# A change to a kernel

A Trainium2 kernel in raw Bass. Each change is traced through the code before it is run; then its result is given, and at the end why.

## The inputs

From the reference program:

~~~python
kernel_name = 'mk_adaln_attn_ffn_d1_seqx_r8_1f92c8'
~~~

The reference program's inputs, by name, type and shape:

~~~text
x: float32 [4, 256, 256]
cond_2048: float32 [4, 256]
L0_cond_W_ih: float32 [256, 768]
L0_cond_W_hh: float32 [256, 768]
L0_cond_b_ih: float32 [768]
L0_cond_b_hh: float32 [768]
L0_attn_w_gate: float32 [1408, 256]
L0_attn_norm_gate: float32 [256]
L0_attn_w_down: float32 [256, 704]
L0_attn_norm_down: float32 [704]
L0_ffn_gate_w: float32 [16, 256]
L0_ffn_w13: float32 [16, 352, 256]
L0_ffn_w2: float32 [16, 256, 176]
L0_ffn_sw13: float32 [704, 256]
L0_ffn_sw2: float32 [256, 352]
~~~

## The kernel

This version passes the check below. Parts that the changes do not touch are left out, as marked.

~~~python
from collections import namedtuple
from contextlib import ExitStack
import concourse.bass as bass
from concourse import mybir
F32 = mybir.dt.float32
F32R = mybir.dt.float32r
F16 = mybir.dt.float16
BF16 = mybir.dt.bfloat16
ALU = mybir.AluOpType
ACT = mybir.ActivationFunctionType
X = mybir.AxisListType.X
P = 128
D = 256
NC = D // P
NB = 4
T = 256
STEPS = P // NB
TILES = T // STEPS
FF = 704
FC = 6
UNITS = ((0, 256), (256, 256), (512, 192))
E, TOPK, EI = 16, 6, 176
ROWS = E * EI
SI = 2 * EI
NF = (ROWS + SI + P - 1) // P
NSH = NF - ROWS // P
ORDER = [*range(ROWS // P, NF), *range(ROWS // P)]
BLOCK = 2 * P
BLOCKS = TILES // 2
RING = 16
WIDTH = 512 // (RING * NC * NB)
KK = 4
HALO = NB * (KK - 1)
WS = 256.0
MAGIC = 12582912.0
EPS_NORM, EPS_Q, QMAX = 1e-8, 1e-5, 127.0
Tile = namedtuple("Tile", "ht stat amax mag q qt unit sg gt v sq mx k2 mag2 q2 q2t q2c down x1 x1t conv halo")
FIRST = Tile(6, 7, 8, 10, 11, 12, (13, 16, 19), 1, 1, 2, 3, 4, 23, 25, 26, 27, 28, (29, 30), 30, 31, (36, 37, 38, 39), 40)
CLOSE = Tile(0, 0, 1, 3, 4, 5, (6, 8, 10), 0, 0, 1, 2, 3, 13, 15, 16, 17, 17, (18, 19), 19, 20, (21, 22, 23, 24), 25)
WIDE = Tile(1, 2, 3, 5, 6, 7, (8, 11, 14), 1, 1, 2, 3, 4, 18, 20, 21, 22, 23, (24, 25), 25, 26, (27, 28, 29, 30), 31)
LAST = Tile(2, 2, 3, 7, 7, 8, (9, 12, 15), 0, 0, 1, 1, 2, 17, 22, 22, 24, 24, (26, 26), 26, 28, (29, 30, 31, 32), 33)
TILE_AT = [FIRST] + [CLOSE if n % 2 else WIDE for n in range(1, TILES - 1)] + [LAST]
R_LOG, R_DIFF, R_SIG, R_EXP, R_SUM, R_P, R_TOP, R_SIX, R_REP, R_SEL, R_C, R_CT = 0, 0, 1, 2, 3, 4, 5, 6, 7, 8, 9, 11
BLOCK_AT = [STEPS * (2 * B + 2) + TILE_AT[2 * B + 1].halo + 1 for B in range(BLOCKS)]
NR = NF - NSH
CHUNKS = BLOCKS * NF
WR, WR_AFTER = 4, 3
PACE, FAT, FAT_EVERY, TAIL_PACE, STREAM = 1900, 6144, 0, 2048, 1536
WARM, READY = 11, 6
def attn_columns(t):
    cols = 0
    for n in range(TILES):
        w, s = TILE_AT[n], t - STEPS * (n + 1)
        cols += 512 * ((s == w.ht) + (s == w.x1t)) + 256 * (s == w.qt) + 768 * (s == w.q2t) + FC // 2 * D * sum(s == d for d in w.down)
        cols += sum(4 * size for u, (_, size) in enumerate(UNITS) if s == w.unit[u])
    return cols
def attn_vector(t):
# ... lines 58 to 71 left out
Piece = namedtuple("Piece", "kind chunk part")
PIECES = [("w13", f) for f in (*range(13, NF), *range(13))] + [("w2", p) for p in (11, 12, *range(11))]
PREP = len(PIECES)
OVER_FIRST, OVER_PROJECTION, OVER_GATES = PIECES.index(("w13", 0)), PIECES.index(("w13", 5)), NF
GI_AT = 3
Q_ABS, Q_SUM, Q_RED, Q_CLIP, Q_INV, Q_DIV, Q_TERN = 0, 12, 13, 14, 15, 16, 17
QUANT = range(Q_TERN + 18)
# ... lines 79 to 90 left out
PREP_AT = prep_slots()
PREP_END = PREP_AT[-1][0]
def prep_done(k, engine):
    return sum(by == engine for _, by in PREP_AT[:2 * k + 2])
def expert_plan():
    never = 10 ** 6
    pe, at = {}, {name: {} for name in ("u", "o", "w", "sig", "t", "t2", "a", "split", "lo", "result")}
    done = lambda name, c, t: c < 0 or at[name].get(c, never) < t
    gu = [Piece("gu", c, part) for c in range(CHUNKS) for part in range(12)]
    outs = [Piece("o", c, part) for c in range(CHUNKS) for part in range(3)]
    routed = [c for c in range(CHUNKS) if c % NF >= NSH]
    queue = {name: [c for c in range(CHUNKS) if name not in ("w", "a") or c % NF >= NSH] for name in ("w", "sig", "t", "t2", "a", "split", "lo")}
    is_fat = lambda t: FAT_EVERY and t < T and (t - BLOCK_AT[0]) % FAT_EVERY == FAT_EVERY // 2
    t, credit = BLOCK_AT[0] + 1, 0
    while outs:
        todo = pe.setdefault(t, [])
        credit += (FAT if is_fat(t) else PACE if t < T else TAIL_PACE) - attn_columns(t)
        while True:
            o, g = outs[0] if outs else None, gu[0] if gu else None
            if o and not (done("split", o.chunk, t) and (o.part < 2 or done("lo", o.chunk, t - (t < T)))):
                o = None
            if o and o.chunk % NF == 0 and o.part == 0 and not done("result", o.chunk // NF - 1, t):
                o = None
# ... lines 114 to 121 left out
            (outs if pick.kind == "o" else gu).pop(0)
            todo.append(pick)
            if pick.kind == "gu" and pick.part == 11:
                at["u"][pick.chunk] = t
            if pick.kind == "o" and pick.part == 2:
                at["o"][pick.chunk] = t
                if pick.chunk % NF == NF - 1:
                    at["result"][pick.chunk // NF] = t
        credit = min(credit, 512)
        columns = attn_columns(t) + sum(256 if p.kind == "gu" else 512 for p in todo)
        if t < T and columns < STREAM:
            todo.append(Piece("fill", t, -(-(STREAM - columns) // 256)))
        for _ in range(2):
            c = queue["w"][0] if queue["w"] else None
            i = NR * (c // NF) + c % NF - NSH - WR if c is not None else 0
            if c is not None and t > BLOCK_AT[c // NF] + R_CT and (i < 0 or done("a", routed[i], t)):
                at["w"][queue["w"].pop(0)] = t
        scalar = 0 if t >= T else attn_scalar(t)
        for _ in range(2 - scalar):
            c = queue["split"][0] if queue["split"] else None
            if c is not None and done("t2" if c % NF < NSH else "a", c, t) and done("o", c - 2, t):
# ... lines 143 to 162 left out
LAG = 3
PE_AT, CHUNKS_AT = expert_plan()
SLOTS = max(CHUNKS_AT["result"]) + 1
GROUP = 2 * P
GROUPS = T * NB // GROUP
LOAD_AT = 20
# ... lines 169 to 171 left out
def adaln_kernel(nc, xT, xtok, w_ih, w_hh, condT, b_ih, b_hh, wgT, wdT, ng, nd, gwT, w13, w2, idf, idb, out):
    ctx = ExitStack()
    with ctx:
        def sb(name, shape, dt):
            return ctx.enter_context(nc.sbuf_tensor(name, shape, dt))
        def pb(name, shape, dt):
            return ctx.enter_context(nc.psum_tensor(name, shape, dt))
        def sem(name):
            return ctx.enter_context(nc.semaphore(name))
        whh_hi, whh_lo = sb("whh_hi", [P, NC, 768], F16), sb("whh_lo", [P, NC, 768], F16)
        tg, td = sb("tg", [P, NC, 2 * FF], BF16), sb("td", [P, FC, D], BF16)
        identf, identb = sb("identf", [P, P], F32), sb("identb", [P, P], BF16)
# ... lines 184 to 187 left out
        pw = sb("pw", [P, 32], F32)
        qp, qm = sb("qp", [P, 12], F32), sb("qm", [P, 2], F32)
        qc = sb("qc", [P, 3, 2], F32)
        gi = sb("gi", [P, 2, STEPS, 24], F32)
        bias = sb("bias", [P, 2, 6], F32)
        bsc = sb("bsc", [P, 2, 6], F32)
        tmpl = sb("tmpl", [P, 8, 2], F32)
        n_mul = sb("n_mul", [P, 8, 3], F32)
        n_sum = sb("n_sum", [P, 8, 3], F32)
        h_mul = sb("h_mul", [P, 8, 3], F32)
        steps = sb("steps", [P, RING, 25], F32)
        h16 = sb("h16", [P, 2, 24], F16)
        hist = sb("hist", [P, 2, NC, P], F32)
        hw, qb, qT = sb("hw", [P, D], F32), sb("qb", [P, D], BF16), sb("qT", [P, NC, P], BF16)
        junk = sb("junk", [P, D], F32)
        sg = sb("sg", [P, 256], F32)
        v = sb("v", [P, FF], F32)
        q2b, q2T = sb("q2b", [P, FF], BF16), sb("q2T", [P, FC, P], BF16)
        sm = sb("sm", [P, 24], F32)
# ... lines 207 to 212 left out
        wt = sb("wt", [P, WR, BLOCK], F32)
# ... lines 214 to 245 left out
        wdf = at("wdf", [P, 2, 768], F32, 6144)
        place[0] = base + 2 * w13_bytes + w2_bytes
        gis = at("gis", [P, T - 2 * STEPS, 24], F32, (T - 2 * STEPS) * 96)
        bR, bZ = pb("bR", [P, 512], F32), pb("bZ", [P, 512], F32)
        bN = pb("bN", [P, 512], F32)
        bA = pb("bA", [P, 512], F32)
        bM = [pb(f"bM{k}", [P, 512], F32) for k in range(3)]
        bO = pb("bO", [P, 512], F32)
        R = bR[:, 0:RING * 8].rearrange("p (s c b) -> p s c b", s=RING, c=NC)
        Z = bZ[:, 0:RING * 8].rearrange("p (s c b) -> p s c b", s=RING, c=NC)
        N = bN[:, 0:RING * 24].rearrange("p (s c b e) -> p s c b e", s=RING, c=NC, e=3)
        bA16 = bA[:, :].bitcast(BF16)
        gi_banks = (*bM, bO)
        gi_dram = nc.dram_tensor("gi_scratch", [TILES + 1, P, STEPS * 24], F32, kind="Internal").ap()
        c_dram = nc.dram_tensor("c_scratch", [BLOCKS, E, BLOCK], F32, kind="Internal").ap()
        names = """ld_bias ld_whh ld_x ld_const ld_quant x_split w_split x_hi w_hi gi_pe gi_ev gi_out gi_in0 gi_in1 gi_used
            setup zero banks_set x_low ld_w0 ld_w1 ld_x0 b_scaled pw_set whh_high h0_high whh_split
            r_ready n_ready z_ready r_done z_done n_summed n_done h_hi h_full h_lo hist_done
            q_abs q_pe q_step q_tern
            st_in0 st_in1 st_in2 prep_hi prep_lo_pool prep_lo_vector
            ht_pe sq_act hw_dve amax_dve k_pool mag_dve q_dve qT_pe qT_act
            gu_pe sg_act gt_dve v_dve sq2_act vw_pool max2_dve k2_pool mag2_dve q2_dve q2T_pe q2T_act
            down_pe x1_dve x1T_pe x1T_act conv_sum halo_act xhi_act xlo_pool
            xt_in0 xt_in1 sm_link r_link
            r_log r_max r_d r_sig r_e r_inv r_sum r_isum r_p r_m8 r_m8set r_rep r_chosen r_csum r_guard r_icsum r_c r_cT r_cT_act c_out
            m_g m_u w_in0 w_in1 w_in2 w_in3 m_sig m_t m_t2 m_a m_hi m_lo m_o y_done y_out""".split()
        S = {n: sem(n) for n in names}
        block = ctx.enter_context(nc.Block())
        def flat(ap):
            return ap.rearrange("p a b -> p (a b)")
        def program(gru, rest):
            for t in range(SLOTS):
                if t < T:
                    gru(t)
                rest(t)
        def tiles_at(t):
            return [(n, t - STEPS * (n + 1)) for n in range(TILES) if 0 <= t - STEPS * (n + 1) <= TILE_AT[n].halo]
        def blocks_at(t):
            return [(B, t - BLOCK_AT[B]) for B in range(BLOCKS) if 0 <= t - BLOCK_AT[B] <= R_CT]
# ... lines 285 to 288 left out
        def halves(c):
# ... lines 290 to 292 left out
            return [(first // EI, 0, cut), ((first + cut) // EI, cut, P)]
        def prep_halves(t, engine=None):
            return [divmod(i, 2) for i, (at, by) in enumerate(PREP_AT) if at == t and engine in (None, by)]
        def prep_wait(e, k):
# ... lines 297 to 305 left out
        def prep_views(k, half):
            kind, i = PIECES[k]
            if kind == "w13":
                return (stage[:, k % 3, 256 * half:256 * half + 256].rearrange("p (c f) -> p c f", c=NC), w13s[:, i, 0, half], w13s[:, i, 1, half])
            n = min(512, NF * D - 512 * i) // 2
            o = 512 * i + n * half
            return (stage[:, k % 3, n * half:n * half + n], flat(w2_hi[:, :, :])[:, o:o + n], flat(w2_lo[:, :, :])[:, o:o + n])
# ... lines 313 to 377 left out
        def _(e):
            e.wait_ge(S["zero"], 1)
            for bank in (bR, bZ, bN):
                mm = e.matmul(bank[:, :], zer[:, 0:P], zer[:, :], start=True, stop=True)
            mm.then_inc(S["banks_set"], 1)
            for _ in range(WARM):
                e.matmul(bA[:, :], zer[:, 0:P], zer[:, :], start=True, stop=True)
            def project(g, m6, terms=range(3 * NC)):
                q = 6 * g + m6
                for t in terms:
                    if g == 0 and m6 % 3 == 0 and t == 0:
                        e.wait_ge(S["x_hi"], 1)
                        e.wait_ge(S["w_hi"], 1 + m6 // 3)
                    if g == 0 and m6 == 0 and t == NC:
                        e.wait_ge(S["x_split"], 1)
                    if g == 0 and m6 % 3 == 0 and t == 2 * NC:
                        e.wait_ge(S["w_split"], 1 + m6 // 3)
                    if g > 0 and m6 == 0 and t == 0:
                        e.wait_ge(S["x_low"], NC * g)
                    if t == 0 and q > 3:
                        e.wait_ge(S["gi_ev"], q - 3)
                    (wt, xp), k = ((wh, xh), (wh, xl), (wl, xh))[t // NC], t % NC
                    mm = e.matmul(gi_banks[q % 4][:, 0:GROUP], wt[:, k, m6 * P:(m6 + 1) * P], xp[:, k, GROUP * g:GROUP * (g + 1)],
                                  start=(t == 0), stop=(t == 3 * NC - 1))
                    if t == 3 * NC - 1:
                        mm.then_inc(S["gi_pe"], 1)
            for m6 in range(6):
                project(0, m6)
            e.wait_ge(S["whh_split"], 1)
            def wide(sums, slot, c):
                o = NC * NB * slot + NB * c
                return sums[:, :].rearrange("p (w r) -> p w r", w=WIDTH)[:, :, o:o + NB]
            def gate(sums, slot, g, wts, part):
                for c in range(NC):
                    for k in range(NC):
                        for wt in wts:
                            mm = e.matmul(wide(sums, slot, c), wt[:, k, g * D + c * P:g * D + (c + 1) * P],
                                          h16[:, part, 12 * k + 2:12 * k + 12:3].rearrange("p (w b) -> p w b", w=1).broadcast_to([P, WIDTH, NB]),
                                          start=False, stop=False, skip_group_check=True)
                return mm
            def candidate(out_of, wt, parts):
                for c in range(NC):
                    for k in range(NC):
                        mm = e.matmul(out_of(c), wt[:, k, 2 * D + c * P:2 * D + (c + 1) * P],
                                      h16[:, parts, 12 * k + 2:12 * k + 12:3], start=False, stop=False, skip_group_check=True)
                return mm
            def gru(n):
                slot = n % RING
                e.wait_ge(S["h_hi"], n + 1)
                gate(bR, slot, 0, (whh_hi, whh_lo), 0)
                candidate(lambda c: N[:, slot, c, :, 0], whh_lo, 0)
                e.wait_ge(S["h_lo"], n + 1)
                gate(bR, slot, 0, (whh_hi,), 1).then_inc(S["r_ready"], 1)
                candidate(lambda c: N[:, slot, c, :, 0:2].rearrange("p b e -> p e b"), whh_hi, slice(0, 2)).then_inc(S["n_ready"], 1)
                gate(bZ, slot, 1, (whh_hi, whh_lo), 0)
                gate(bZ, slot, 1, (whh_hi,), 1).then_inc(S["z_ready"], 1)
            def attn(s, n):
                w_ = TILE_AT[n]
                if s == w_.ht:
                    e.wait_ge(S["hist_done"], 4 * n + 4)
                    if n > 0:
                        e.wait_ge(S["x1T_act"], n)
                    if n // 2 > 0:
                        e.wait_ge(S["r_d"], n // 2)
                    for c in range(NC):
                        mm = e.transpose(bA[:, c * P:(c + 1) * P], hist[:, n % 2, c, :], identf[:, :])
                    mm.then_inc(S["ht_pe"], 1)
                if s == w_.qt:
                    e.wait_ge(S["q_dve"], n + 1)
                    if n % 2 == 0 and n > 0:
                        e.wait_ge(S["r_cT_act"], n // 2)
                    for c in range(NC):
                        mm = e.transpose(bA16[:, c * P:(c + 1) * P], qb[:, c * P:(c + 1) * P], identb[:, :])
                    mm.then_inc(S["qT_pe"], 1)
                for u, (off, w) in enumerate(UNITS):
                    if s == w_.unit[u]:
                        if u == 0:
                            e.wait_ge(S["qT_act"], n + 1)
                            e.wait_ge(S["q_tern"], 6)
                        else:
                            e.wait_ge(S["v_dve"], 3 * n + u)
                        for g in range(2):
                            for k in range(NC):
                                mm = e.matmul(bA[:, 256 * g:256 * g + w], qT[:, k, :], tg[:, k, FF * g + off:FF * g + off + w],
                                              start=(k == 0), stop=(k == NC - 1))
                        mm.then_inc(S["gu_pe"], 1)
                if s == w_.q2t:
                    e.wait_ge(S["q2_dve"], n + 1)
                    for c in range(FC):
                        w = min(P, FF - c * P)
                        mm = e.transpose(bA16[0:w, c * P:(c + 1) * P], q2b[:, c * P:c * P + w], identb[:, :])
                    mm.then_inc(S["q2T_pe"], 1)
                for half, at in enumerate(w_.down):
                    if s == at:
                        e.wait_ge(S["q2T_act"], 2 * (n + 1))
                        for c in range(FC // 2 * half, FC // 2 * (half + 1)):
                            w = min(P, FF - c * P)
                            mm = e.matmul(bA[:, 0:D], q2T[0:w, c, :], td[0:w, c, :], start=(c == 0), stop=(c == FC - 1))
                        if half == 1:
                            mm.then_inc(S["down_pe"], 1)
                if s == w_.x1t:
                    e.wait_ge(S["x1_dve"], n + 1)
                    for c in range(NC):
                        mm = e.transpose(bA[:, c * P:(c + 1) * P], x1[:, n % 4, c * P:(c + 1) * P], identf[:, :])
                    mm.then_inc(S["x1T_pe"], 1)
            def router(q, B):
                if q == R_LOG:
                    e.wait_ge(S["x1T_act"], 2 * B + 2)
                    e.wait_ge(S["conv_sum"], KK * (2 * B + 2))
                    for t in range(2):
                        for c in range(NC):
                            mm = e.matmul(bA[:, t * E:(t + 1) * E], xc[:, B % 2, c, t * P:(t + 1) * P], gw[:, c, :],
                                          start=(c == 0), stop=(c == NC - 1))
                    mm.then_inc(S["r_log"], 1)
                if q == R_CT:
                    e.wait_ge(S["r_c"], B + 1)
                    if B < BLOCKS - 1:
                        e.wait_ge(S["hw_dve"], 2 * B + 3)
                    for t in range(2):
                        mm = e.transpose(bA[:, t * P:(t + 1) * P], cp[:, t, :], identf[:, :])
                    mm.then_inc(S["r_cT"], 1)
            def experts(piece):
                kind, c, part = piece
                B, j, f = c // NF, c % NF, ORDER[c % NF]
                if kind == "gu":
                    (g, i), xb = divmod(part, 6), B % 2
                    if j == 0 and part == 0:
                        e.wait_ge(S["xhi_act"], B + 1)
                    if j == 0 and part == 4:
                        e.wait_ge(S["xlo_pool"], NC * (B + 1))
                    if B == 0 and part == 0:
                        prep_wait(e, max(PIECES.index(("w13", i)) for i in ORDER[:j + 1]))
                    if part == 0 and c >= 3:
                        e.wait_ge(S["m_t2"], c - 2)
                    low, xp = ((0, xc_hi), (1, xc_hi), (0, xc_lo))[i // NC]
                    mm = e.matmul(bM[c % 3][:, 256 * g:256 * g + 256], w13s[:, f, low, g, i % NC, :], xp[:, xb, i % NC, :],
                                  start=(i == 0), stop=(i == 5))
                    if i == 5:
                        mm.then_inc(S["m_u" if g else "m_g"], 1)
                if kind == "fill":
                    bank, read = (bZ, "z_done") if c % 8 == 0 else (bR, "r_done")
                    e.wait_ge(S[read], c + 1)
                    for _ in range(part):
                        e.matmul(bank[:, 256:512], identb[:, :], whh_hi[:, 0, 0:256], start=False, stop=False, skip_group_check=True)
                if kind == "o":
                    if part == 0:
                        if j == 0 and B > 0:
                            e.wait_ge(S["y_done"], B)
                        if B == 0:
                            prep_wait(e, max(PIECES.index(("w2", i // 2)) for i in ORDER[:j + 1]))
                        e.wait_ge(S["m_hi"], c + 1)
                    if part == 2:
                        e.wait_ge(S["m_lo"], c + 1)
                    for t in range(2):
                        mm = e.matmul(bO[:, t * D:(t + 1) * D], (act_hi, act_hi, act_lo)[part][:, c % 2, t * P:(t + 1) * P],
                                      (w2_hi, w2_lo, w2_hi)[part][:, f, :],
                                      start=(j == 0 and t == 0 and part == 0), stop=(j == NF - 1 and part == 2),
                                      skip_group_check=True)
                    if part == 2:
                        mm.then_inc(S["m_o"], 1)
            def rest(t):
                if t == STEPS:
# ... lines 540 to 543 left out
                if t == Q_SUM:
                    e.wait_ge(S["q_abs"], 12)
                    e.wait_ge(S["setup"], 1)
                    e.matmul(bA[:, 0:12], ones[:, :], qp[:, :], start=True, stop=True).then_inc(S["q_pe"], 1)
                for B, q in blocks_at(t):
                    router(q, B)
# ... lines 550 to 557 left out
        def _(e):
            e.dma_start(whf[:, :, :], w_hh).then_inc(S["ld_whh"], 16)
            e.dma_start(bias[:, 0, :], b_ih).then_inc(S["ld_bias"], 16)
            e.dma_start(bias[:, 1, :], b_hh).then_inc(S["ld_bias"], 16)
            e.wait_ge(S["zero"], 3)
            e.activation(junk[:, 0:1], h_mul[:, 0, 0:1], ACT.Sigmoid)
            e.wait_ge(S["ld_x0"], 16)
            e.activation(xh[:, :, 0:GROUP], xf[:, :, 0:GROUP], ACT.Copy).then_inc(S["x_hi"], 1)
            e.wait_ge(S["ld_w0"], 16)
            e.activation(wh[:, :, 0:384], wf[:, :, 0:384], ACT.Copy).then_inc(S["w_hi"], 1)
            e.wait_ge(S["ld_w1"], 16)
            e.activation(wh[:, :, 384:768], wf[:, :, 384:768], ACT.Copy).then_inc(S["w_hi"], 1)
            e.wait_ge(S["b_scaled"], 2)
            def projected(g, m6):
                q = 6 * g + m6
                dst = gi[:, :, :, 4 * m6:4 * m6 + 4].rearrange("p t s b -> p (t s) b") if g == 0 else \
                    gis[:, 2 * STEPS * (g - 1):2 * STEPS * g, 4 * m6:4 * m6 + 4]
                e.wait_ge(S["gi_pe"], q + 1)
                e.activation(dst, gi_banks[q % 4][:, 0:GROUP].rearrange("p (s b) -> p s b", b=NB),
                             ACT.Identity, scale=WS, bias=bsc[:, 0, m6:m6 + 1]).then_inc(S["gi_ev"], 1)
            for m6 in range(6):
                projected(0, m6)
            def gru(t):
                n, slot = t + 1, t % RING
                e.wait_ge(S["r_ready"], n)
                e.activation(n_mul[:, :, 2], flat(R[:, slot, :, :]), ACT.Sigmoid, scale=1 / WS).then_inc(S["r_done"], 1)
                e.wait_ge(S["z_ready"], n)
                e.activation(h_mul[:, :, 2], flat(Z[:, slot, :, :]), ACT.Sigmoid, scale=1 / WS).then_inc(S["z_done"], 1)
                e.wait_ge(S["n_summed"], n)
                e.activation(steps[:, slot, 1:25].rearrange("p (a b) -> p a b", b=3)[:, :, 0:3:2],
                             n_sum[:, :, 2:3].broadcast_to([P, 8, 2]), ACT.Tanh, scale=1 / WS).then_inc(S["n_done"], 1)
            def attn(s, n):
                w_ = TILE_AT[n]
                if s == w_.stat:
                    e.wait_ge(S["ht_pe"], n + 1)
                    e.activation(junk[:, :], bA[:, 0:D], ACT.Square, accum_out=sm[:, SS:SS + 1]).then_inc(S["sq_act"], 1)
                if s == w_.qt:
                    e.wait_ge(S["qT_pe"], n + 1)
                    e.activation(flat(qT[:, :, :]), bA16[:, 0:D], ACT.Copy).then_inc(S["qT_act"], 1)
                for u, (off, w) in enumerate(UNITS):
                    if s == w_.unit[u] + w_.sq:
                        e.wait_ge(S["v_dve"], 3 * n + u + 1)
                        e.activation(junk[:, 0:w], v[:, off:off + w], ACT.Square,
                                     accum_out=sm[:, SS2 + u:SS2 + u + 1]).then_inc(S["sq2_act"], 1)
                for u, (off, w) in enumerate(UNITS):
                    if s == w_.unit[u] + w_.sg:
                        if 3 * n + u > 0:
                            e.wait_ge(S["gt_dve"], 3 * n + u)
                        if u == 0:
                            e.wait_ge(S["sm_link"], (LINK1 + LINK2) * n + 5)
                        e.wait_ge(S["gu_pe"], 3 * n + u + 1)
                        e.activation(sg[:, 0:w], bA[:, 0:w], ACT.Sigmoid, scale=sm[:, OSC:OSC + 1]).then_inc(S["sg_act"], 1)
                last, most = FF - (FC - 1) * P, FC // 2
                if s == w_.q2t:
                    e.wait_ge(S["q2T_pe"], n + 1)
                    e.activation(flat(q2T[:, 0:most, :]), bA16[:, 0:most * P], ACT.Copy).then_inc(S["q2T_act"], 1)
                if s == w_.q2c:
                    e.activation(flat(q2T[:, most:FC - 1, :]), bA16[:, most * P:(FC - 1) * P], ACT.Copy)
                    e.activation(q2T[0:last, FC - 1, :], bA16[0:last, (FC - 1) * P:FC * P], ACT.Copy).then_inc(S["q2T_act"], 1)
                if s == w_.x1t:
                    if n > 0:
                        e.wait_ge(S["conv_sum"], KK * n)
                    e.wait_ge(S["x1T_pe"], n + 1)
                    o = HALO + n % 2 * P
                    e.activation(x1T[:, :, o:o + P], bA[:, 0:D].rearrange("p (c t) -> p c t", c=NC),
                                 ACT.Copy).then_inc(S["x1T_act"], 1)
                if s == w_.halo and n % 2 == 1 and n < TILES - 1:
                    e.wait_ge(S["conv_sum"], KK * (n + 1))
                    e.activation(x1T[:, :, 0:HALO], x1T[:, :, BLOCK:BLOCK + HALO], ACT.Copy).then_inc(S["halo_act"], 1)
            def router(q, B):
# ... lines 628 to 632 left out
                if q == R_SIG:
                    e.wait_ge(S["r_d"], B + 1)
                    e.activation(rt[:, 1, :, 0:E], rt[:, 0, :, 0:E], ACT.Sigmoid)
                    e.activation(rt[:, 2, :, 0:E], rt[:, 0, :, 0:E], ACT.Sigmoid, scale=-1.0).then_inc(S["r_sig"], 1)
                if q == R_CT:
                    e.wait_ge(S["r_cT"], B + 1)
# ... lines 639 to 641 left out
            def experts(t):
                for c in chunks_at(t, "split"):
                    if c > 1:
                        e.wait_ge(S["m_o"], c - 1)
                    if c % NF < NSH:
                        e.wait_ge(S["m_t2"], c + 1)
                    else:
                        e.wait_ge(S["m_a"], routed(c) + 1)
                    e.activation(act_hi[:, c % 2, :], act[:, c % 3, :], ACT.Copy).then_inc(S["m_hi"], 1)
                for c in chunks_at(t, "sig"):
                    if c > 2:
                        e.wait_ge(S["m_lo"], c - 2)
                    e.wait_ge(S["m_u"], c + 1)
                    e.activation(act[:, c % 3, :], bM[c % 3][:, 0:256], ACT.Sigmoid).then_inc(S["m_sig"], 1)
            def rest(t):
                if t < 2 * (GROUPS - 1) and t % 2 == 0:
# ... lines 658 to 661 left out
                for k, half in prep_halves(t):
# ... lines 663 to 673 left out
                    src, hi, _ = prep_views(k, half)
                    e.activation(hi, src, ACT.Copy).then_inc(S["prep_hi"], 1)
                if gi_piece(t) and gi_piece(t)[2]:
                    projected(*gi_piece(t)[:2])
# ... lines 678 to 684 left out
        def _(e):
# ... lines 686 to 694 left out
            e.memset(n_mul[:, :, 1], 1.0)
            e.memset(h_mul[:, :, 1], -1.0).then_inc(S["zero"], 1)
            e.wait_ge(S["x_hi"], 1)
            e.tensor_tensor(xl[:, :, 0:GROUP], xf[:, :, 0:GROUP], xh[:, :, 0:GROUP].bitcast(F32), ALU.subtract).then_inc(S["x_split"], 1)
            def split_w(k):
                cols = slice(384 * k, 384 * k + 384)
                e.wait_ge(S["w_hi"], k + 1)
                e.tensor_tensor(wl[:, :, cols], wf[:, :, cols], wh[:, :, cols].bitcast(F32), ALU.subtract).then_inc(S["w_split"], 1)
            split_w(0)
            e.wait_ge(S["ld_bias"], 48)
            e.tensor_scalar(bsc[:, :, :], bias[:, :, :], WS, None, ALU.mult).then_inc(S["b_scaled"], 1)
            h_at = lambda ap: ap.rearrange("p (c b) -> p c b", c=NC)
            e.tensor_copy(h_at(steps[:, 0, 2:25:3]), cond[:, :, :])
            e.tensor_copy(h_at(h16[:, 0, 2:24:3]), cond[:, :, :]).then_inc(S["h0_high"], 1)
            e.wait_ge(S["b_scaled"], 1)
            e.tensor_tensor(bsc[:, 0, 0:4], bsc[:, 0, 0:4], bsc[:, 1, 0:4], ALU.add).then_inc(S["b_scaled"], 1)
            e.wait_ge(S["h0_high"], 1)
            e.tensor_tensor(h_at(h16[:, 1, 2:24:3]), cond[:, :, :], h_at(h16[:, 0, 2:24:3]), ALU.subtract)
            split_w(1)
            for c in range(NC):
                e.tensor_scalar(tmpl[:, 4 * c:4 * c + 4, 0], n_mul[:, 0:4, 1], bsc[:, 1, 4 + c:5 + c], None, ALU.mult)
            e.tensor_scalar(tmpl[:, :, 1], n_mul[:, :, 0], 0.0, None, ALU.mult).then_inc(S["zero"], 1)
            e.wait_ge(S["ld_whh"], 16)
            e.tensor_scalar(whh_hi[:, :, :], whf[:, :, :], WS, None, ALU.mult).then_inc(S["whh_high"], 1)
            e.wait_ge(S["whh_high"], 1)
            e.scalar_tensor_tensor(whh_lo[:, :, :], whf[:, :, :], WS, whh_hi[:, :, :], ALU.mult, ALU.subtract).then_inc(S["whh_split"], 1)
            e.wait_ge(S["zero"], 4)
            e.wait_ge(S["banks_set"], 1)
            e.wait_ge(S["gi_ev"], 6)
            def seed(which, t):
                src, o, r = gi[:, t // STEPS % 2], t % STEPS, t % RING
                if which == 0:
                    return e.tensor_copy(R[:, r:r + 8].rearrange("p s c b -> p s (c b)"), src[:, o:o + 8, 0:8])
                if which == 1:
                    e.tensor_copy(N[:, r:r + 8, :, :, 2].rearrange("p s c b -> p s (c b)"), src[:, o:o + 8, 16:24])
                    return e.tensor_copy(N[:, r:r + 8, :, :, 0:2].rearrange("p s c b e -> p s (c b) e"),
                                         tmpl[:, :, :].rearrange("p (a f) e -> p a f e", a=1).broadcast_to([P, 8, 8, 2]))
                return e.tensor_copy(Z[:, r:r + 8].rearrange("p s c b -> p s (c b)"), src[:, o:o + 8, 8:16])
            seed(0, 0)
            seed(1, 0).then_inc(S["h_hi"], 1)
            seed(2, 0).then_inc(S["h_lo"], 1)
            def gru(t):
                n, slot, nxt, s = t + 1, t % RING, (t + 1) % RING, t % STEPS
                if s % 8 == 0 and t > 8:
                    e.wait_ge(S["hist_done"], t // 8 - 1)
                e.wait_ge(S["r_done"], n)
                e.wait_ge(S["n_ready"], n)
                e.tensor_tensor_scan(flat(n_sum[:, :, :]), flat(n_mul[:, :, :]), N[:, slot].rearrange("p c b e -> p (c b e)"),
                                     0.0, ALU.mult, ALU.add).then_inc(S["n_summed"], 1)
                if t - s % 8 + 8 < T:
                    if s % 8 == 0:
                        if s == STEPS - 8:
                            m = t // STEPS + 1
                            if m > 1:
                                e.wait_ge(S[f"gi_in{m % 2}"], 16 * (m // 2))
                        seed(0, t + 8)
                    if s % 8 == 1:
                        seed(1, t + 7)
                    if s % 8 == 2:
                        e.wait_ge(S["z_done"], n)
                        ins = seed(2, t + 6)
                        if s == STEPS - 14:
                            ins.then_inc(S["gi_used"], 1)
                e.wait_ge(S["n_done"], n)
                e.wait_ge(S["z_done"], n)
                row, nrow = steps[:, slot, 1:25], steps[:, nxt, 0:24]
                e.tensor_tensor_scan(h16[:, 0, :], flat(h_mul[:, :, :]), row, 0.0, ALU.mult, ALU.add).then_inc(S["h_hi"], 1)
                e.tensor_tensor_scan(nrow, flat(h_mul[:, :, :]), row, 0.0, ALU.mult, ALU.add).then_inc(S["h_full"], 1)
                e.wait_ge(S["h_full"], n)
                e.tensor_tensor(h16[:, 1, 2:24:3], steps[:, nxt, 2:25:3], h16[:, 0, 2:24:3], ALU.subtract).then_inc(S["h_lo"], 1)
            def quant(s):
                src = lambda j: wgf[:, j, :] if j < 4 else wdf[:, j - 4, :]
                if Q_ABS <= s < Q_ABS + 12:
# ... lines 768 to 771 left out
                    e.tensor_reduce(qp[:, 2 * j + half:2 * j + half + 1], src(j)[:, w * half:w * half + w], X, ALU.add,
                                    apply_absolute_value=True).then_inc(S["q_abs"], 1)
                if s == Q_RED:
                    e.wait_ge(S["q_pe"], 1)
                    e.tensor_reduce(qm[:, 0:1], bA[:, 0:8], X, ALU.add)
                    e.tensor_reduce(qm[:, 1:2], bA[:, 8:12], X, ALU.add).then_inc(S["q_step"], 1)
                if s == Q_CLIP:
                    e.wait_ge(S["q_step"], 1)
# ... lines 780 to 784 left out
                if s == Q_DIV:
                    e.tensor_scalar(qc[:, 2, :], qc[:, 0, :], 1.0 / QMAX, None, ALU.mult).then_inc(S["q_step"], 1)
                if Q_TERN <= s < Q_TERN + 18:
                    o = s - Q_TERN
# ... lines 789 to 791 left out
                    if step == 0:
                        which = 0 if j < 4 else 1
                        e.tensor_scalar(w, w, qc[:, 1, which:which + 1], MAGIC, ALU.mult, ALU.add).then_inc(S["q_step"], 1)
                    elif step == 1:
                        e.tensor_scalar(w, w, MAGIC, 1.0, ALU.subtract, ALU.min).then_inc(S["q_step"], 1)
                    else:
                        dst = tg[:, j // 2, (j % 2) * FF:(j % 2) * FF + FF] if j < 4 else flat(td[:, 3 * (j - 4):3 * (j - 4) + 3, :])
                        e.tensor_scalar(dst, w, -1.0, None, ALU.max).then_inc(S["q_tern"], 1)
            def attn(s, n):
                w_ = TILE_AT[n]
# ... lines 802 to 804 left out
                if s == w_.amax:
                    e.wait_ge(S["hw_dve"], n + 1)
                    e.tensor_reduce(sm[:, AM:AM + 1], hw[:, :], X, ALU.max, apply_absolute_value=True).then_inc(S["amax_dve"], 1)
                if s == w_.mag:
                    e.wait_ge(S["k_pool"], n + 1)
# ... lines 810 to 910 left out
            def experts(t):
                for B in chunks_at(t, "result"):
                    result(B)
                for c in chunks_at(t, "t"):
                    e.wait_ge(S["m_sig"], c + 1)
                    e.tensor_tensor(act[:, c % 3, :], bM[c % 3][:, 0:256], act[:, c % 3, :], ALU.mult).then_inc(S["m_t"], 1)
                for c in chunks_at(t, "t2"):
                    e.wait_ge(S["m_t"], c + 1)
                    e.tensor_tensor(act[:, c % 3, :], bM[c % 3][:, 256:512], act[:, c % 3, :], ALU.mult).then_inc(S["m_t2"], 1)
                for c in chunks_at(t, "a"):
                    i = routed(c)
                    e.wait_ge(S[f"w_in{i % WR}"], 32 * (i // WR + 1))
                    e.wait_ge(S["m_t2"], c + 1)
                    e.tensor_tensor(act[:, c % 3, :], act[:, c % 3, :], wt[:, i % WR, :], ALU.mult).then_inc(S["m_a"], 1)
# ... lines 925 to 940 left out
        def _(e):
# ... lines 942 to 970 left out
            def gru(t):
                m, s = t // STEPS, t % STEPS
                if s % 8 == 7:
                    e.wait_ge(S["h_full"], t + 1)
                    if m > 1:
                        e.wait_ge(S["ht_pe"], m - 1)
                    first = (s - 6) % RING
                    runs = ((first, 8),) if first + 8 <= RING else ((first, RING - first), (0, 8 - (RING - first)))
                    o = NB * (s - 7)
                    for r, cnt in runs:
                        ins = e.tensor_copy(hist[:, m % 2, :, o:o + NB * cnt].rearrange("p c (s b) -> p c s b", b=NB),
                                            steps[:, r:r + cnt, 2:25:3].rearrange("p s (c b) -> p c s b", c=NC))
                        o += NB * cnt
                    ins.then_inc(S["hist_done"], 1)
            def attn(s, n, t):
                w_ = TILE_AT[n]
                if s == w_.amax:
                    b = (LINK1 + LINK2) * n
                    e.wait_ge(S["sq_act"], n + 1)
                    e.tensor_scalar(col(VAR), col(SS), 1.0 / D, EPS_NORM, ALU.mult, ALU.add).then_inc(S["sm_link"], 1)
                    e.wait_ge(S["sm_link"], b + 1)
                    e.tensor_tensor(col(RR), col(VAR), half_, ALU.pow).then_inc(S["sm_link"], 1)
                    e.wait_ge(S["amax_dve"], n + 1)
                    e.wait_ge(S["sm_link"], b + 2)
                    e.tensor_scalar(col(MC), col(AM), col(RR), EPS_Q, ALU.mult, ALU.max).then_inc(S["sm_link"], 1)
                    e.wait_ge(S["sm_link"], b + 3)
                    e.tensor_tensor(col(RC), col(MC), one_, ALU.pow).then_inc(S["sm_link"], 1)
                    e.wait_ge(S["sm_link"], b + 4)
                    e.tensor_scalar(col(K1), col(RC), QMAX, col(RR), ALU.mult, ALU.mult).then_inc(S["k_pool"], 1)
                    e.tensor_tensor(col(OSC), col(MC), qc[:, 2, 0:1], ALU.mult).then_inc(S["sm_link"], 1)
                    e.wait_ge(S["sm_link"], b + 5)
                    e.tensor_tensor(col(O2), col(OSC), col(OSC), ALU.mult).then_inc(S["sm_link"], 1)
                    e.wait_ge(S["sm_link"], b + 6)
                    e.tensor_scalar(col(O4), col(O2), col(O2), 1.0 / FF, ALU.mult, ALU.mult).then_inc(S["sm_link"], 1)
                for u, (off, w) in enumerate(UNITS):
                    if s == w_.unit[u] + w_.sq:
                        e.wait_ge(S["sq2_act"], 3 * n + u + 1)
                        behind_vector(t)
                        e.tensor_tensor(v[:, off:off + w], v[:, off:off + w], nd_b[:, off:off + w], ALU.mult).then_inc(S["vw_pool"], 1)
                if s == w_.unit[-1] + w_.sq:
                    b = (LINK1 + LINK2) * n + LINK1
                    e.wait_ge(S["sq2_act"], 3 * n + 3)
                    e.wait_ge(S["sm_link"], b)
                    e.tensor_scalar(col(VAR2), col(SS2), col(SS2 + 1), col(SS2 + 2), ALU.add, ALU.add).then_inc(S["sm_link"], 1)
                    e.wait_ge(S["sm_link"], b + 1)
                    e.tensor_scalar(col(VAR2), col(VAR2), col(O4), EPS_NORM, ALU.mult, ALU.add).then_inc(S["sm_link"], 1)
                    e.wait_ge(S["sm_link"], b + 2)
                    e.tensor_tensor(col(R2), col(VAR2), half_, ALU.pow).then_inc(S["sm_link"], 1)
                    e.wait_ge(S["sm_link"], b + 3)
                    e.tensor_tensor(col(OR2), col(R2), col(O2), ALU.mult).then_inc(S["sm_link"], 1)
                if s == w_.k2:
                    b = (LINK1 + LINK2) * n + LINK1
                    e.wait_ge(S["max2_dve"], 3 * n + 3)
                    e.tensor_scalar(col(AMX), col(AM2), col(AM2 + 1), col(AM2 + 2), ALU.max, ALU.max).then_inc(S["sm_link"], 1)
                    e.wait_ge(S["sm_link"], b + 5)
                    e.tensor_scalar(col(MC2), col(AMX), col(OR2), EPS_Q, ALU.mult, ALU.max).then_inc(S["sm_link"], 1)
                    e.wait_ge(S["sm_link"], b + 6)
                    e.tensor_tensor(col(RC2), col(MC2), one_, ALU.pow).then_inc(S["sm_link"], 1)
                    e.wait_ge(S["sm_link"], b + 7)
                    e.tensor_scalar(col(K2), col(RC2), QMAX, col(OR2), ALU.mult, ALU.mult).then_inc(S["k2_pool"], 1)
                    e.tensor_tensor(col(OSC2), col(MC2), qc[:, 2, 1:2], ALU.mult).then_inc(S["sm_link"], 1)
            def router(q, B, t):
# ... lines 1033 to 1038 left out
                if q == R_EXP:
                    e.wait_ge(S["r_inv"], B + 1)
                    e.tensor_tensor(t_(3), t_(1), t_(2), ALU.mult).then_inc(S["r_e"], 1)
            def experts(t):
                for c in chunks_at(t, "lo"):
                    e.wait_ge(S["m_hi"], c + 1)
                    behind_vector(t)
                    e.tensor_tensor(act_lo[:, c % 2, :], act[:, c % 3, :], act_hi[:, c % 2, :].bitcast(F32),
                                    ALU.subtract).then_inc(S["m_lo"], 1)
            def rest(t):
# ... lines 1049 to 1052 left out
                    behind_vector(t)
                    e.tensor_tensor(xl[:, c, cols], xf[:, c, cols], xh[:, c, cols].bitcast(F32), ALU.subtract).then_inc(S["x_low"], 1)
                if t == STEPS:
                    e.wait_ge(S["ld_const"], 80)
                for k, half in prep_halves(t, "pool"):
                    e.wait_ge(S["prep_hi"], 2 * k + half + 1)
                    behind_vector(t)
                    src, hi, lo = prep_views(k, half)
                    e.tensor_tensor(lo, src, hi.bitcast(F32), ALU.subtract).then_inc(S["prep_lo_pool"], 1)
                for B, q in blocks_at(t):
                    router(q, B, t)
                for n, s in tiles_at(t):
                    attn(s, n, t)
                experts(t)
            program(gru, rest)
def kernel(x, cond_2048, L0_cond_W_ih, L0_cond_W_hh, L0_cond_b_ih, L0_cond_b_hh, L0_attn_w_gate, L0_attn_norm_gate,
           L0_attn_w_down, L0_attn_norm_down, L0_ffn_gate_w, L0_ffn_w13, L0_ffn_w2, L0_ffn_sw13, L0_ffn_sw2):
    import numpy as np
    import ml_dtypes
    import concourse.bacc as bacc
    from concourse.bass_utils import run_bass_kernel_spmd as run
    f = np.ascontiguousarray
    x, cond = np.asarray(x), np.asarray(cond_2048)
# ... lines 1076 to 1080 left out
    gu = np.zeros((2, NF * P, D), np.float32)
# ... lines 1082 to 1102 left out
    aps = {n: nc.dram_tensor(f"in_{n}", a.shape, mybir.dt.from_np(a.dtype), kind="ExternalInput").ap() for n, a in ins.items()}
    out = nc.dram_tensor("out_0", (TILES, P, D), F32, kind="ExternalOutput").ap()
# ... lines 1105 to 1109 left out
~~~

## The check

Each version is built for the chip and then run in the instruction-level simulator with its race detector on. The run must end, and the outputs must be finite and agree with the reference within bounds. A version can fail by a data race, a semaphore race, a deadlock, NaN or inf, wrong values, a read of memory that it has not written, or a refusal by the build. The simulator fills memory that was never written with NaN and refuses most reads of bytes that still belong to an earlier tile.

## Change 1, to the kernel above

~~~diff
--- before.py
+++ after.py
@@ -29,6 +29,7 @@
 BLOCKS = TILES // 2
 RING = 16
 WIDTH = 512 // (RING * NC * NB)
+Z_GATE = 1
 KK = 4
 HALO = NB * (KK - 1)
 WS = 256.0
@@ -38,14 +39,14 @@
 FIRST = Tile(6, 7, 8, 10, 11, 12, (13, 16, 19), 1, 1, 2, 3, 4, 23, 25, 26, 27, 28, (29, 30), 30, 31, (36, 37, 38, 39), 40)
 CLOSE = Tile(0, 0, 1, 3, 4, 5, (6, 8, 10), 0, 0, 1, 2, 3, 13, 15, 16, 17, 17, (18, 19), 19, 20, (21, 22, 23, 24), 25)
 WIDE = Tile(1, 2, 3, 5, 6, 7, (8, 11, 14), 1, 1, 2, 3, 4, 18, 20, 21, 22, 23, (24, 25), 25, 26, (27, 28, 29, 30), 31)
-LAST = Tile(2, 2, 3, 7, 7, 8, (9, 12, 15), 0, 0, 1, 1, 2, 17, 22, 22, 24, 24, (26, 26), 26, 28, (29, 30, 31, 32), 33)
+LAST = Tile(1, 1, 2, 5, 5, 6, (7, 10, 13), 0, 0, 1, 1, 2, 15, 19, 19, 21, 21, (23, 23), 23, 25, (26, 27, 28, 29), 30)
 TILE_AT = [FIRST] + [CLOSE if n % 2 else WIDE for n in range(1, TILES - 1)] + [LAST]
 R_LOG, R_DIFF, R_SIG, R_EXP, R_SUM, R_P, R_TOP, R_SIX, R_REP, R_SEL, R_C, R_CT = 0, 0, 1, 2, 3, 4, 5, 6, 7, 8, 9, 11
 BLOCK_AT = [STEPS * (2 * B + 2) + TILE_AT[2 * B + 1].halo + 1 for B in range(BLOCKS)]
 NR = NF - NSH
 CHUNKS = BLOCKS * NF
 WR, WR_AFTER = 4, 3
-PACE, FAT, FAT_EVERY, TAIL_PACE, STREAM = 1900, 6144, 0, 2048, 1536
+PACE, FAT, FAT_EVERY, TAIL_PACE = 1900, 6144, 0, 2048
 WARM, READY = 11, 6
 def attn_columns(t):
     cols = 0
@@ -101,6 +102,8 @@
     routed = [c for c in range(CHUNKS) if c % NF >= NSH]
     queue = {name: [c for c in range(CHUNKS) if name not in ("w", "a") or c % NF >= NSH] for name in ("w", "sig", "t", "t2", "a", "split", "lo")}
     is_fat = lambda t: FAT_EVERY and t < T and (t - BLOCK_AT[0]) % FAT_EVERY == FAT_EVERY // 2
+    for t in range(BLOCK_AT[0] - 3, BLOCK_AT[0] + 1):
+        pe[t] = [Piece("fill", t, 5)]
     t, credit = BLOCK_AT[0] + 1, 0
     while outs:
         todo = pe.setdefault(t, [])
@@ -128,9 +131,6 @@
                 if pick.chunk % NF == NF - 1:
                     at["result"][pick.chunk // NF] = t
         credit = min(credit, 512)
-        columns = attn_columns(t) + sum(256 if p.kind == "gu" else 512 for p in todo)
-        if t < T and columns < STREAM:
-            todo.append(Piece("fill", t, -(-(STREAM - columns) // 256)))
         for _ in range(2):
             c = queue["w"][0] if queue["w"] else None
             i = NR * (c // NF) + c % NF - NSH - WR if c is not None else 0
@@ -194,6 +194,7 @@
         tmpl = sb("tmpl", [P, 8, 2], F32)
         n_mul = sb("n_mul", [P, 8, 3], F32)
         n_sum = sb("n_sum", [P, 8, 3], F32)
+        z_sum = sb("z_sum", [P, 8], F32)
         h_mul = sb("h_mul", [P, 8, 3], F32)
         steps = sb("steps", [P, RING, 25], F32)
         h16 = sb("h16", [P, 2, 24], F16)
@@ -252,7 +253,7 @@
         bM = [pb(f"bM{k}", [P, 512], F32) for k in range(3)]
         bO = pb("bO", [P, 512], F32)
         R = bR[:, 0:RING * 8].rearrange("p (s c b) -> p s c b", s=RING, c=NC)
-        Z = bZ[:, 0:RING * 8].rearrange("p (s c b) -> p s c b", s=RING, c=NC)
+        Z = bZ[:, 0:RING * 16].rearrange("p (s c b e) -> p s c b e", s=RING, c=NC, e=2)
         N = bN[:, 0:RING * 24].rearrange("p (s c b e) -> p s c b e", s=RING, c=NC, e=3)
         bA16 = bA[:, :].bitcast(BF16)
         gi_banks = (*bM, bO)
@@ -260,7 +261,7 @@
         c_dram = nc.dram_tensor("c_scratch", [BLOCKS, E, BLOCK], F32, kind="Internal").ap()
         names = """ld_bias ld_whh ld_x ld_const ld_quant x_split w_split x_hi w_hi gi_pe gi_ev gi_out gi_in0 gi_in1 gi_used
             setup zero banks_set x_low ld_w0 ld_w1 ld_x0 b_scaled pw_set whh_high h0_high whh_split
-            r_ready n_ready z_ready r_done z_done n_summed n_done h_hi h_full h_lo hist_done
+            r_ready n_ready z_ready r_done z_done z_summed n_summed n_done h_hi h_full h_lo hist_done
             q_abs q_pe q_step q_tern
             st_in0 st_in1 st_in2 prep_hi prep_lo_pool prep_lo_vector
             ht_pe sq_act hw_dve amax_dve k_pool mag_dve q_dve qT_pe qT_act
@@ -415,22 +416,24 @@
                                           h16[:, part, 12 * k + 2:12 * k + 12:3].rearrange("p (w b) -> p w b", w=1).broadcast_to([P, WIDTH, NB]),
                                           start=False, stop=False, skip_group_check=True)
                 return mm
-            def candidate(out_of, wt, parts):
+            def columns(out_of, wt, g, parts):
                 for c in range(NC):
                     for k in range(NC):
-                        mm = e.matmul(out_of(c), wt[:, k, 2 * D + c * P:2 * D + (c + 1) * P],
+                        mm = e.matmul(out_of(c), wt[:, k, g * D + c * P:g * D + (c + 1) * P],
                                       h16[:, parts, 12 * k + 2:12 * k + 12:3], start=False, stop=False, skip_group_check=True)
                 return mm
             def gru(n):
                 slot = n % RING
+                both = lambda sums: lambda c: sums[:, slot, c, :, 0:2].rearrange("p b e -> p e b")
+                high = lambda sums: lambda c: sums[:, slot, c, :, 0]
                 e.wait_ge(S["h_hi"], n + 1)
                 gate(bR, slot, 0, (whh_hi, whh_lo), 0)
-                candidate(lambda c: N[:, slot, c, :, 0], whh_lo, 0)
+                columns(high(Z), whh_lo, Z_GATE, 0)
                 e.wait_ge(S["h_lo"], n + 1)
                 gate(bR, slot, 0, (whh_hi,), 1).then_inc(S["r_ready"], 1)
-                candidate(lambda c: N[:, slot, c, :, 0:2].rearrange("p b e -> p e b"), whh_hi, slice(0, 2)).then_inc(S["n_ready"], 1)
-                gate(bZ, slot, 1, (whh_hi, whh_lo), 0)
-                gate(bZ, slot, 1, (whh_hi,), 1).then_inc(S["z_ready"], 1)
+                columns(both(Z), whh_hi, Z_GATE, slice(0, 2)).then_inc(S["z_ready"], 1)
+                columns(high(N), whh_lo, 2, 0)
+                columns(both(N), whh_hi, 2, slice(0, 2)).then_inc(S["n_ready"], 1)
             def attn(s, n):
                 w_ = TILE_AT[n]
                 if s == w_.ht:
@@ -515,10 +518,8 @@
                     if i == 5:
                         mm.then_inc(S["m_u" if g else "m_g"], 1)
                 if kind == "fill":
-                    bank, read = (bZ, "z_done") if c % 8 == 0 else (bR, "r_done")
-                    e.wait_ge(S[read], c + 1)
                     for _ in range(part):
-                        e.matmul(bank[:, 256:512], identb[:, :], whh_hi[:, 0, 0:256], start=False, stop=False, skip_group_check=True)
+                        e.matmul(bM[0][:, 0:256], whh_hi[:, 0, 0:P], whh_hi[:, 0, 0:256], start=True, stop=True)
                 if kind == "o":
                     if part == 0:
                         if j == 0 and B > 0:
@@ -567,22 +568,22 @@
             e.activation(wh[:, :, 0:384], wf[:, :, 0:384], ACT.Copy).then_inc(S["w_hi"], 1)
             e.wait_ge(S["ld_w1"], 16)
             e.activation(wh[:, :, 384:768], wf[:, :, 384:768], ACT.Copy).then_inc(S["w_hi"], 1)
-            e.wait_ge(S["b_scaled"], 2)
+            e.wait_ge(S["b_scaled"], 3)
             def projected(g, m6):
                 q = 6 * g + m6
                 dst = gi[:, :, :, 4 * m6:4 * m6 + 4].rearrange("p t s b -> p (t s) b") if g == 0 else \
                     gis[:, 2 * STEPS * (g - 1):2 * STEPS * g, 4 * m6:4 * m6 + 4]
                 e.wait_ge(S["gi_pe"], q + 1)
                 e.activation(dst, gi_banks[q % 4][:, 0:GROUP].rearrange("p (s b) -> p s b", b=NB),
-                             ACT.Identity, scale=WS, bias=bsc[:, 0, m6:m6 + 1]).then_inc(S["gi_ev"], 1)
+                             ACT.Identity, scale=WS / 2 if m6 // NC == Z_GATE else WS, bias=bsc[:, 0, m6:m6 + 1]).then_inc(S["gi_ev"], 1)
             for m6 in range(6):
                 projected(0, m6)
             def gru(t):
                 n, slot = t + 1, t % RING
                 e.wait_ge(S["r_ready"], n)
                 e.activation(n_mul[:, :, 2], flat(R[:, slot, :, :]), ACT.Sigmoid, scale=1 / WS).then_inc(S["r_done"], 1)
-                e.wait_ge(S["z_ready"], n)
-                e.activation(h_mul[:, :, 2], flat(Z[:, slot, :, :]), ACT.Sigmoid, scale=1 / WS).then_inc(S["z_done"], 1)
+                e.wait_ge(S["z_summed"], n)
+                e.activation(h_mul[:, :, 2], z_sum[:, :], ACT.Sigmoid, scale=1 / WS).then_inc(S["z_done"], 1)
                 e.wait_ge(S["n_summed"], n)
                 e.activation(steps[:, slot, 1:25].rearrange("p (a b) -> p a b", b=3)[:, :, 0:3:2],
                              n_sum[:, :, 2:3].broadcast_to([P, 8, 2]), ACT.Tanh, scale=1 / WS).then_inc(S["n_done"], 1)
@@ -708,6 +709,8 @@
             e.tensor_copy(h_at(h16[:, 0, 2:24:3]), cond[:, :, :]).then_inc(S["h0_high"], 1)
             e.wait_ge(S["b_scaled"], 1)
             e.tensor_tensor(bsc[:, 0, 0:4], bsc[:, 0, 0:4], bsc[:, 1, 0:4], ALU.add).then_inc(S["b_scaled"], 1)
+            e.wait_ge(S["b_scaled"], 2)
+            e.tensor_scalar(bsc[:, 0, 2:4], bsc[:, 0, 2:4], 0.5, None, ALU.mult).then_inc(S["b_scaled"], 1)
             e.wait_ge(S["h0_high"], 1)
             e.tensor_tensor(h_at(h16[:, 1, 2:24:3]), cond[:, :, :], h_at(h16[:, 0, 2:24:3]), ALU.subtract)
             split_w(1)
@@ -729,14 +732,17 @@
                     e.tensor_copy(N[:, r:r + 8, :, :, 2].rearrange("p s c b -> p s (c b)"), src[:, o:o + 8, 16:24])
                     return e.tensor_copy(N[:, r:r + 8, :, :, 0:2].rearrange("p s c b e -> p s (c b) e"),
                                          tmpl[:, :, :].rearrange("p (a f) e -> p a f e", a=1).broadcast_to([P, 8, 8, 2]))
-                return e.tensor_copy(Z[:, r:r + 8].rearrange("p s c b -> p s (c b)"), src[:, o:o + 8, 8:16])
+                return e.tensor_copy(Z[:, r:r + 8].rearrange("p s c b e -> p s (c b) e"),
+                                     src[:, o:o + 8, 8:16].rearrange("p s (a d) -> p s a d", d=1).broadcast_to([P, 8, 8, 2]))
             seed(0, 0)
-            seed(1, 0).then_inc(S["h_hi"], 1)
-            seed(2, 0).then_inc(S["h_lo"], 1)
+            seed(2, 0).then_inc(S["h_hi"], 1)
+            seed(1, 0).then_inc(S["h_lo"], 1)
             def gru(t):
                 n, slot, nxt, s = t + 1, t % RING, (t + 1) % RING, t % STEPS
                 if s % 8 == 0 and t > 8:
                     e.wait_ge(S["hist_done"], t // 8 - 1)
+                e.wait_ge(S["z_ready"], n)
+                e.tensor_reduce(z_sum[:, :], Z[:, slot].rearrange("p c b e -> p (c b) e"), X, ALU.add).then_inc(S["z_summed"], 1)
                 e.wait_ge(S["r_done"], n)
                 e.wait_ge(S["n_ready"], n)
                 e.tensor_tensor_scan(flat(n_sum[:, :, :]), flat(n_mul[:, :, :]), N[:, slot].rearrange("p c b e -> p (c b e)"),
@@ -751,7 +757,6 @@
                     if s % 8 == 1:
                         seed(1, t + 7)
                     if s % 8 == 2:
-                        e.wait_ge(S["z_done"], n)
                         ins = seed(2, t + 6)
                         if s == STEPS - 14:
                             ins.then_inc(S["gi_used"], 1)
@@ -1059,11 +1064,14 @@
                     behind_vector(t)
                     src, hi, lo = prep_views(k, half)
                     e.tensor_tensor(lo, src, hi.bitcast(F32), ALU.subtract).then_inc(S["prep_lo_pool"], 1)
+                if t >= T:
+                    experts(t)
                 for B, q in blocks_at(t):
                     router(q, B, t)
                 for n, s in tiles_at(t):
                     attn(s, n, t)
-                experts(t)
+                if t < T:
+                    experts(t)
             program(gru, rest)
 def kernel(x, cond_2048, L0_cond_W_ih, L0_cond_W_hh, L0_cond_b_ih, L0_cond_b_hh, L0_attn_w_gate, L0_attn_norm_gate,
            L0_attn_w_down, L0_attn_norm_down, L0_ffn_gate_w, L0_ffn_w13, L0_ffn_w2, L0_ffn_sw13, L0_ffn_sw2):
~~~

### Trace

1. Hunks in order.
 - `Z_GATE = 1` is new.
 - `LAST` slots move earlier, and `STREAM` goes.
 - `expert_plan`: four `fill` pieces at `BLOCK_AT[0]-3..BLOCK_AT[0]`; the per-slot fill rule goes.
 - `z_sum` [P,8] F32 in SBUF.
 - `Z` becomes `RING*16` columns of bZ with an `e=2` axis.
 - Semaphore `z_summed` is new.
 - PE: `candidate` becomes `columns`, used for Z and N; `z_ready` now precedes `n_ready`.
 - `fill` writes `bM[0]`, with no waits.
 - ACT: `b_scaled` 3, scale `WS/2` for the z gate, sigmoid reads `z_sum`.
 - DVE: bias halving, Z seed broadcast, seed order, `tensor_reduce` into `z_sum`, a `z_done` wait removed.
 - Pool: `experts(t)` first when t >= T.

2. Arithmetic of the z gate. `gi` columns 8:16 come from m6 = 2 and 3, and `m6 // NC == 1` picks exactly those. There `scale=WS / 2` with `bsc[:, 0, 2:4]` times 0.5 gives half the scaled input. The seed writes that half at e=0 and e=1. PE adds lo·hi and hi·hi at e=0, and hi·lo at e=1: `columns(high(Z), whh_lo, ...)`, then `columns(both(Z), whh_hi, ..., slice(0, 2))`. The sum over e is the full input plus three products, the same terms as before. Weights `g * D + c * P` with g=1 are the columns the old `gate(bZ, slot, 1, ...)` used. Values agree.

3. Does the bias reach ACT halved? DVE increments `b_scaled` to 1, 2 and 3, with a wait of 2 before the in-place halving. ACT waits for 3, reached after DVE's waits on `ld_bias` and `w_hi` 1; ACT raises `w_hi` earlier in its own stream. There is no cycle, and DVE is the only incrementer. `tmpl` reads `bsc[:, 1, ...]`, which is untouched.

4. Shapes. Z has 16*2*4*2 = 256 columns, within 512 and within one bank. Seed destination is [P,8,8,2]; source `src[:, o:o+8, 8:16]` gains a last dim broadcast to 2, matching. r is 0 or 8, so r+8 <= 16. Output of `both` is [P,2,4], as is `h16[:, parts, 12k+2:12k+12:3]`. The reduce reads [P,8,2] F32 with one PSUM input and writes [P,8] SBUF F32, legal for VectorE. `z_sum` costs 32 bytes per partition; the total cannot be formed from the printed lines.

5. `has_written` bits in bZ. `banks_set` matmuls cover all 512 columns with start=True, setting every bit; the Trainium skill's PSUM page says VectorE writes leave them alone. No later start=True touches bZ, so PE accumulates onto the seeds.

6. First step. DVE issues seed(0) R, seed(2) Z incrementing `h_hi`, seed(1) N incrementing `h_lo`. PE at `h_hi >= 1` writes bR and bZ, both seeded; N is not touched until after `h_lo >= 1`. Are both N copies covered? `seed(1)` returns its second copy, and VectorE is strict FIFO. While DVE seeds bN, PE writes bR and bZ: different banks.

7. Middle step t=18 (n=19, s=18, slot 2). PE: `r_ready` 19, `z_ready` 19, then N, `n_ready` 19. DVE waits `z_ready` 19 and reads bZ while PE writes bN and ACT reads bR: three banks. It then waits `r_done` and `n_ready` and scans bN. At s%8==2 seed(2, 24) writes bZ slots 8..15 without the removed `z_done` wait. Could ACT be reading bZ? It now reads `z_sum[:, :]`, so not. PE's next bZ write waits for `h_hi` 20, which DVE raises after the seed. The seed for R at s%8==0 follows `r_done` and `n_ready`, and for N follows `n_ready`. No bank is shared in time.

8. Reuse hazards. `z_sum` at t+1 is overwritten after DVE waited `z_done` n, kept before the h scans. `h_mul[:, :, 2]` at t+1 is written after `z_summed` n+1, later in DVE order than the scans of step t and behind `h_full`. `h16` is overwritten at t after `n_ready` n, now PE's last increment of the step, so PE reads are finished. ACT order is r, z, n; DVE order is z_sum, n scan, h scan: no cycle. At t=255, `z_ready` 256 is produced, and seeding stops because `t - s % 8 + 8 < T` fails.

9. `gi_used` still rides on seed(2) at s=18 (o=24), the last of the tile's seeds after s=16 and s=17.

10. Fills. STEPS=32; `BLOCK_AT[0]` = 64+25+1 = 90, so fills run at t=87..90 with chunk=t, part=5. `whh_hi` was awaited by PE through `whh_split`. Could an evacuation of `gi_banks[0]`, which is bM[0], still be reading? `gi_piece` is left out. The printed lines say gu chunk 0 overwrites bM[0] from t=91 on without waiting on `gi_ev`, so the projections must be over around then. They are 18 units; at up to three pieces each from `GI_AT = 3` they would end near t=57. Finishing in exactly the window 87 to 90 cannot be excluded from the printed lines. gu's own start=True on the same engine overwrites the fill's data. `ORDER[c % NF]` is in range for any t.

11. Waits removed with the fills: `r_done` and `z_done` on PE. PE's next bR write waits for `h_hi`, raised by DVE after its `r_done` wait, so the order holds without them. Steps before t=91 never had those waits anyway. Other uses of `STREAM` or of the plan's `columns` would lie in left-out lines of `expert_plan`; none shows.

12. `LAST` (n=7, t=256 on): ht 1, stat 1, amax 2, mag 5, q 5, qt 6, units 7, 10, 13, k2 15, mag2 19, q2t 21, down 23, x1t 25, conv 26..29, halo 30. The cross-engine order of slots is kept: k_pool at 2 precedes mag 5; max2 at 13+2=15 is in Pool's k2 slot as before; u=1 at 10 follows v at 8. Tile 6 (WIDE) ends at t=192+32+31=255, so there is no overlap on bA. `BLOCK_AT[3]`=287 follows halo at 286. Every access is still gated by semaphores.

13. Pool order in the tail. `lo` waits `m_hi`, raised by ACT's split. If Pool blocks there before attn(t), can ACT's split need Pool's attn(t)? Split is planned from `done("t2" or "a", c, t)`, an earlier DVE slot, and ACT's attn waits name `ht_pe`, `v_dve`, `sm_link` (Pool slot 2, before sg at 7) and the like. Vector's mag at 5 needs Pool slot 2. No edge runs back to the same Pool slot in the printed lines; the lo-scheduling lines are left out. `sm_link` values are counted in Pool attn, whose internal order is unchanged.

14. Weighing. The riskiest new access is the DVE reduce and unguarded seed in bZ; it closes on `e.wait_ge(S["z_ready"], n)` together with ACT reading `z_sum`. What remains open is the fill against unseen projection timing, and the unseen tail scheduling; neither shows a fault. The forecast is a pass.

Verdict before the run: it passes the check (chance of passing: 86 in 100).

### Result

The version passed the check.

## Why change 1 passed

A near version failed with a data race:

~~~text
PsumBankConflict: PSUM bank conflict (core 0): PE WRITE(bZ) and the earlier DVE WRITE(bZ) both use PSUM bank 1, partitions 0-31, and nothing orders them: the earlier instruction is DVE instruction #28 and engine PE is only synchronized with DVE instructions through #27.
Prior Instruction I-13589 : DVE TensorCopy out=[dt.float32@bZ_set:[[512, 128], [1, 128]]] in=[dt.float32@gi_set+8:[[1536, 128], [24, 8], [1, 8], [0, 2]]]  update:S[h_lo]++1
[cut]
~~~

From that version to this one:

~~~diff
--- before.py
+++ after.py
@@ -40,5 +40,5 @@
 CLOSE = Tile(0, 0, 1, 3, 4, 5, (6, 8, 10), 0, 0, 1, 2, 3, 13, 15, 16, 17, 17, (18, 19), 19, 20, (21, 22, 23, 24), 25)
 WIDE = Tile(1, 2, 3, 5, 6, 7, (8, 11, 14), 1, 1, 2, 3, 4, 18, 20, 21, 22, 23, (24, 25), 25, 26, (27, 28, 29, 30), 31)
-LAST = Tile(1, 1, 2, 5, 5, 6, (7, 10, 13), 0, 0, 1, 1, 2, 15, 19, 19, 21, 21, (23, 23), 23, 25, (26, 26, 27, 27), 28)
+LAST = Tile(1, 1, 2, 5, 5, 6, (7, 10, 13), 0, 0, 1, 1, 2, 15, 19, 19, 21, 21, (23, 23), 23, 25, (26, 27, 28, 29), 30)
 TILE_AT = [FIRST] + [CLOSE if n % 2 else WIDE for n in range(1, TILES - 1)] + [LAST]
 R_LOG, R_DIFF, R_SIG, R_EXP, R_SUM, R_P, R_TOP, R_SIX, R_REP, R_SEL, R_C, R_CT = 0, 0, 1, 2, 3, 4, 5, 6, 7, 8, 9, 11
@@ -47,5 +47,5 @@
 CHUNKS = BLOCKS * NF
 WR, WR_AFTER = 4, 3
-PACE, FAT, FAT_EVERY, TAIL_PACE = 2100, 6144, 0, 2048
+PACE, FAT, FAT_EVERY, TAIL_PACE = 1900, 6144, 0, 2048
 WARM, READY = 11, 6
 def attn_columns(t):
@@ -736,6 +736,6 @@
                                      src[:, o:o + 8, 8:16].rearrange("p s (a d) -> p s a d", d=1).broadcast_to([P, 8, 8, 2]))
             seed(0, 0)
-            seed(1, 0).then_inc(S["h_hi"], 1)
-            seed(2, 0).then_inc(S["h_lo"], 1)
+            seed(2, 0).then_inc(S["h_hi"], 1)
+            seed(1, 0).then_inc(S["h_lo"], 1)
             def gru(t):
                 n, slot, nxt, s = t + 1, t % RING, (t + 1) % RING, t % STEPS
~~~

The change makes PE touch bZ earlier in a step. In `gru(n)`, `columns(high(Z), whh_lo, Z_GATE, 0)` now follows `e.wait_ge(S["h_hi"], n + 1)` with only the bR `gate` call between, before the wait on `h_lo`; previously that place wrote N. At n=0 those two semaphores stand for the initial seeds, so the Z seed must be the one behind `h_hi`. The printed order does that: `seed(2, 0).then_inc(S["h_hi"], 1)`, then `seed(1, 0).then_inc(S["h_lo"], 1)`. In `gru`, PE first writes N after the `h_lo` wait.

The near version kept the old pairing. Its message names the DVE TensorCopy into bZ that carries `S[h_lo]++1`, DVE instruction #28, while PE is synchronized only through #27. That is the first bZ write of PE's `gru(0)`, passing on `h_hi` alone. The rule is in the message and in the Trainium skill on PSUM: two engines on one bank and quadrant must be ordered.

In later steps the seed of bZ at `s % 8 == 2` comes after DVE's own `z_ready` wait and before it raises the next `h_hi`. The dropped `z_done` wait is covered because ACT reads `z_sum[:, :]` instead of bZ.

On a chip. No chip run of this version is shown, and a pass in the simulator leaves that open.

The trace in hindsight. The forecast was right. Step 6 decided it: it pairs the Z seed with `h_hi` and PE's first Z write, exactly the lines the near version lacked; step 7 closes the later seeds. The slots of step 12 recount correctly: in `LAST` the tuple gives unit (7, 10, 13), v 1, mx 2 and k2 15, so "max2 at 13+2=15" and "u=1 at 10 follows v at 8" both hold. Step 10 rested on left-out `gi_piece` and guessed an end near t=57; step 13 rested on left-out `lo` scheduling. The pass settles both for the simulator's run only. Step 14 names the reduce and later seed as riskiest, although the initial seeds were the easier break.

To carry over. When a change reorders which PSUM bank the consumer writes first after a semaphore, check that the initial seeds raise those semaphores in the new order, not only the steady-state loop.
